# A change to a kernel

A Trainium2 kernel in raw Bass. Each change is traced through the code before it is run; then its result is given, and at the end why.

## The inputs

From the reference program:

~~~python
kernel_name = 'mk_gnn_preln_d2_gnn_r8_59b4fa'
~~~

The reference program's inputs, by name, type and shape:

~~~text
x: float32 [6250, 128]
src: int32 [106250]
dst: int32 [106250]
edge_type_16: int32 [106250]
L0_gnn_W1: float32 [128, 128]
L0_gnn_b1: float32 [128]
L0_gnn_W2: float32 [128, 128]
L0_gnn_b2: float32 [128]
L1_gnn_edge_emb_W: float32 [16, 32]
L1_gnn_msg_W: float32 [128, 160]
L1_gnn_msg_b: float32 [128]
L1_gnn_upd_W: float32 [128, 128]
L1_gnn_upd_b: float32 [128]
L1_gnn_ln_g: float32 [128]
L1_gnn_ln_b: float32 [128]
~~~

## The kernel

This version passes the check below. Parts that the changes do not touch are left out, as marked.

~~~python
import concourse.bass as bass
from concourse import mybir
from contextlib import ExitStack
P = 128
C = 8
GE = C * P
GROUPS_STEP = 4
STEPS_MAIN = 13
BLOCK_C = GROUPS_STEP * C
GROUPS = 2 * STEPS_MAIN * GROUPS_STEP
def gnn_program(nc, N, x, src, dst, first_dst, etype_cols, etype, W1T, b1, W2T, b2, embT, msgWT, msg_b,
                updWT, upd_b, ln_g, ln_b, out):
    fp32 = mybir.dt.float32
    fp16 = mybir.dt.float16
    bf16 = mybir.dt.bfloat16
    i32 = mybir.dt.int32
    ALU = mybir.AluOpType
    ACT = mybir.ActivationFunctionType
# ... lines 19 to 24 stand in the diff
    FIRST_GROUP = B * GROUPS_STEP
    BLOCK_COLS = (B + 1) * BLOCK_C
# ... lines 27 to 36 stand in the diff
    EPS = 1e-5
    K3 = 3
    ctx = ExitStack()
    with ctx:
        def sb(name, shape, dt=fp32):
            return ctx.enter_context(nc.sbuf_tensor(name, shape, dt))
        def sem(name):
            return ctx.enter_context(nc.semaphore(name))
        def sems(name, n):
            return [sem(f"{name}{k}") for k in range(n)]
# ... lines 47 to 54 stand in the diff
        src_all = sb("src_all", [P, (GROUPS + 2) * C], i32)
        dst_all = sb("dst_all", [P, GROUPS * C], i32)
        base_all = sb("base_all", [P, GROUPS], i32)
# ... lines 58 to 67 stand in the diff
        far_w = sb("far_w", [P, C])
        fb_idx_cols = sb("fb_idx_cols", [P, C], i32)
        columns = sb("columns", [P, P])
        columns_b = sb("columns_b", [P, P], bf16)
        columns1_b = sb("columns1_b", [P, WIN_B], bf16)
        columns1_h = sb("columns1_h", [P, P], fp16)
        part_no = sb("part_no", [P, 1])
        part_i = sb("part_i", [K3 * TYPES, 2], i32)
        type_no = sb("type_no", [K3 * TYPES, 1])
        third = sb("third", [K3 * TYPES, 1])
        masks = sb("masks", [K3 * TYPES, K3])
        ones = sb("ones", [P, P])
# ... lines 80 to 86 left out
        wt = sb("wt", [ETD, F])
        wu = sb("wu", [P, F])
        emb = sb("emb", [ETD, K3, TYPES])
# ... lines 90 to 94 left out
        type_rows = sb("type_rows", [K3 * TYPES, F], bf16)
        idx = [sb(f"idx{s}", [P, C], i32) for s in range(2)]
        rows = [sb(f"rows{s}", [P, C, K3 * F], bf16) for s in range(2)]
        rows_f = [r[:, :, :].rearrange("p c f -> p (c f)")[:, 0:2 * GE].bitcast(fp32).rearrange("p (c f) -> p c f", f=F)
                  for r in rows]
# ... lines 100 to 107 stand in the diff
        xres = x_or_cnt[:, 0:TILES * F].rearrange("p (t f) -> p t f", f=F)
        htab = sb("htab", [P, TILES, K3 * F], bf16)
# ... lines 110 to 124 left out
        def carver(region):
            at = [0]
            def take(shape, dt=fp32, size=4):
                a, at[0] = carve(region, at[0], shape, dt, size)
                return a
# ... lines 130 to 136 stand in the diff
        mean_T = [take([P, n * P]) for _, n in HALVES]
        hslot = [take([P, n, F]) for _, n in HALVES]
# ... lines 139 to 142 left out
        region_b = sb("region_b", [P, 7500])
        take = carver(region_b)
        BC, T = BLOCK_C, TILES
        in_tile = take([P, T, BC], fp16, 2)
# ... lines 147 to 162 stand in the diff
        cnt_ps = [banks[:, 0, (2 * s + 1) * P:(2 * s + 2) * P] for s in range(2)]
# ... lines 164 to 174 stand in the diff
        edges_in = sem("edges_in")
        x_in = sem("x_in")
        weights_in = sem("weights_in")
        consts = sem("consts")
        cleared = sem("cleared")
# ... lines 180 to 187 stand in the diff
        hot_ready = sems("hot_ready", 4)
        summed = sems("summed", 4)
        types_loaded = sems("types_loaded", 4)
        types_hot_ready = sems("types_hot_ready", 4)
        types_done = sems("types_done", 4)
        pre_ready = sems("pre_ready", 4)
        msgs_ready = sems("msgs_ready", 4)
        added = sems("added", 5)
        counted = sems("counted", 5)
        src_loaded = sems("src_loaded", U)
        src_hot_ready = sem("src_hot_ready")
# ... lines 199 to 206 stand in the diff
        third_ready = sem("third_ready")
        in_tile_ready = sem("in_tile_ready")
        before_done = sem("before_done")
        coded_ready = sem("coded_ready")
        table_done = sem("table_done")
        code_f_ready = sem("code_f_ready")
# ... lines 213 to 228 left out
        mean_ready = sems("mean_ready", 2)
        post_done = sems("post_done", 2)
        post_read = sems("post_read", 2)
# ... lines 232 to 234 left out
        h_ready = sems("h_ready", 2)
        rest_h = sems("rest_h", 2)
        second_h = sems("second_h", 2)
        parts_ready = sems("parts_ready", 2)
# ... lines 239 to 245 stand in the diff
        stored = sems("stored", 2)
        out_stored = sems("out_stored", 2)
# ... lines 248 to 250 left out
        FB_ALL = GROUPS * WINDOWS
# ... lines 252 to 257 left out
        class Steps:
            def __init__(self, eng):
                self.eng, self.base, self.n = eng, 0, 0
            def done(self, ins):
                ins.then_inc(dve_step, 1)
                self.n += 1
            def wait(self):
                self.eng.wait_ge(dve_step, self.base + self.n)
# ... lines 266 to 273 left out
        class Count:
            def __init__(self, eng, layer, b, first, own=()):
                self.eng, self.layer, self.b, self.first = eng, layer, b, first
                self.K = b + layer * B
# ... lines 278 to 284 stand in the diff
                    return times * self.K + plus
                if (times, plus) not in self.have:
                    self.have[times, plus] = self.eng.snap(self.eng.to_reg(self.K * times + plus))
# ... lines 288 to 293 stand in the diff
                return self(times, 0)
        def tiles(i, h):
            t0, n = HALVES[h]
            return bass.ds(i * STEP + t0, n)
        def nodes(i, h):
# ... lines 299 to 305 stand in the diff
        def _(sp):
            sp.dma_start(src_all[:, 0:GROUPS * C], src).then_inc(edges_in, 16)
            sp.dma_start(src_all[:, GROUPS * C:], src[:, FIRST_GROUP * C:(FIRST_GROUP + 2) * C]).then_inc(edges_in, 16)
            sp.dma_start(dst_all[:, :], dst).then_inc(edges_in, 16)
            sp.dma_start(base_all[:, :], first_dst.partition_broadcast(P)).then_inc(edges_in, 16)
            sp.dma_start(far[:, 0:BLOCK_COLS].bitcast(i32), etype_cols[:, 0:BLOCK_COLS]).then_inc(edges_in, 16)
            sp.dma_start(xres, x_v).then_inc(x_in, 16)
            for to, w in ((w1, W1T), (w2, W2T), (wm, msgWT[0:F, :]), (wt, msgWT[F:F + ETD, :]), (wu, updWT)):
                sp.dma_start(to[:, :], w).then_inc(weights_in, 16)
# ... lines 315 to 349 left out
            for layer in range(LAYERS):
# ... lines 351 to 357 left out
                def step(b, first):
                    c = Count(sp, layer, b, first, [(32, 32)] if layer == 0 else [])
# ... lines 360 to 375 stand in the diff
                        if layer == 0 and u == 5:
                            store_codes(b + 1, b + 2)
                loop(sp, B, step, peel=layer != 1)
            sp.wait_ge(far_known, 1)
            with sp.If(sp.value_load(flag[0:1, 0:1], min_val=0, max_val=P) > 0):
                sp.wait_ge(added[4], LAYERS * B)
# ... lines 382 to 461 left out
        def _(act):
            def normalise(i, h, to, func, inp, k):
                t0, n = HALVES[h]
                for j in range(n):
                    t = bass.ds(i * STEP + (t0 + j), 1)
                    last = nc.scalar.activation(to[h][:, j:j + 1, :], inp(j, t), func,
                                                bias=nmr[k][:, t], scale=rstd[k][:, t])
                return last
# ... lines 470 to 473 left out
            def first_parts(i, h, layer, what, value):
                what.then_inc(h_ready[h], 1)
                act.wait_ge(h_ready[h], i * 2 + (layer * 2 * STEPS + 1))
                nc.scalar.activation(htab[:, tiles(i, h), part(0)], value[h], ACT.Copy).then_inc(h_ready[h], 1)
            x_tiles = lambda j, t: xres[:, t, :]
            act.wait_ge(consts, CONSTS)
            make_std(1)
            def first_rows(i, first):
                for h in range(2):
                    if not first:
                        act.wait_ge(rest_h[h], i)
                    first_parts(i, h, 0, normalise(i, h, hslot, ACT.Relu, x_tiles, 0), hslot)
# ... lines 486 to 505 stand in the diff
                            nc.scalar.activation(rows_f[gi % 2], rows_f[gi % 2], ACT.Relu).then_inc(msgs_ready[gi], 1)
                loop(act, B, step, peel=layer != 1)
                if layer == 2:
                    act.wait_ge(far_known, 1)
                    with act.If(act.value_load(flag[0:1, 0:1], min_val=0, max_val=P) > 0):
                        def fb_step(g, first):
                            act.wait_ge(fb_pre, g + 1)
                            nc.scalar.activation(rows_f[0], rows_f[0], ACT.Relu).then_inc(fb_msgs, 1)
# ... lines 514 to 532 left out
                if layer == 0:
                    loop(act, STEPS, layer0_rows)
                elif layer == 1:
                    make_std(2)
                    loop(act, STEPS, layer1_rows, peel=True)
            def input_again(i, first):
# ... lines 539 to 545 stand in the diff
                for h in range(2):
                    if not first:
                        act.wait_ge(scaled[h], i)
                    normalise(i, h, rslot, ACT.Identity, lambda j, t: hres[:, t, :], 2).then_inc(z_ready[h], 1)
            loop(act, STEPS, last_rows, peel=True)
        @block.tensor
        def _(pe):
            def mm(to, left, right, start=True, stop=True):
# ... lines 554 to 560 stand in the diff
                        last = mm(sum_ps[s], rows_f[s][:, c, :], hot[s][:, c, :], c == 0, c == C - 1)
                        continue
                    for k in range(K3):
                        last = mm(sum_ps[s], rows[s][:, c, part(k)], hot_b[s][:, c, :],
# ... lines 565 to 569 left out
            def type_rows_of_group(s):
                for c in range(C):
                    last = mm(type_ps[:, c, :], types_hot[s][:, c * P:(c + 1) * P], type_rows[:, :])
                return last
            def sort_before(n):
                pe.wait_ge(in_tile_ready, n)
                for c in range(BLOCK_C):
                    last = mm(before_ps, below[:, :], in_tile[:, :, c], c == 0, c == BLOCK_C - 1)
                last.then_inc(before_done, 1)
            def sort_table(n):
                pe.wait_ge(coded_ready, n)
                for c in range(BLOCK_C):
                    last = mm(table_ps, slot_hot[:, c, :], coded[:, :, c], c == 0, c == BLOCK_C - 1)
                last.then_inc(table_done, 1)
            def sort_turn(n, before):
                pe.wait_ge(consts, CONSTS)
                pe.wait_ge(code_f_ready, n)
                if before is not None:
                    pe.wait_ge(code_T_ready, before)
# ... lines 589 to 606 stand in the diff
                    last = mm(bsum_ps, picked[u % 2][:, j, part(k)], right, begin and k == 0, end and k == K3 - 1)
                return last
# ... lines 609 to 612 left out
            for layer in range(LAYERS):
                def unit(c, u):
                    if u < U:
                        pe.wait_ge(src_hot_ready, c.unit(u))
                    if u > 0:
                        pe.wait_ge(dst_hot_ready, c.unit(u - 1))
                    if u == 1 and not c.none:
                        pe.wait_ge(added[4], c.before())
                    if layer == 2:
# ... lines 622 to 651 stand in the diff
                            pe.wait_ge(types_hot_ready[gi], b + 1)
                            if gi > 0 or not first:
# ... lines 654 to 674 left out
                        else:
                            pe.wait_ge(gathered[gi], c.here(16 * C))
# ... lines 677 to 681 left out
                    pe.wait_ge(parts_ready[h], (layer + 1) * STEPS)
# ... lines 683 to 689 stand in the diff
                    def fb_group(g, first):
# ... lines 691 to 693 left out
                        def fb_window(w, first):
                            if layer == 2:
                                pe.wait_ge(fb_msgs, g + 1)
                            else:
                                pe.wait_ge(fb_gathered, g * (16 * C) + 16 * C * (layer * GROUPS + 1))
# ... lines 699 to 704 left out
                def node_products(h, left, weight, bias, bias_left):
                    for j in range(HALVES[h][1]):
                        at = slice(j * P, (j + 1) * P)
                        mm(post_ps[h][:, j, :], left[h][:, at], weight[:, :], True, False)
                        last = mm(post_ps[h][:, j, :], bias_left(h, at), rows_b[0:1, bias, :], False, True)
# ... lines 710 to 739 left out
        def _(dve):
            steps = Steps(dve)
            V = nc.vector
            def chained(*instructions):
                for make in instructions:
                    steps.done(make())
                    steps.wait()
# ... lines 747 to 784 left out
            steps.done(V.tensor_tensor(per_group(rel), per_group(dst_all),
                                       base_all[:, :].unsqueeze(2).broadcast_to([P, GROUPS, C]), ALU.subtract))
            int_a, int_b = region_b[:, 0:BLOCK_COLS].bitcast(i32), region_b[:, BLOCK_COLS:2 * BLOCK_COLS].bitcast(i32)
# ... lines 788 to 803 stand in the diff
            flat = lambda a: a.rearrange("p t c -> p (t c)")
# ... lines 805 to 810 left out
            def sort_ranks(b, n):
                dve.wait_ge(before_done, n)
                steps.wait()
                chained(lambda: V.tensor_tensor(prod, seen, before_ps.unsqueeze(2).broadcast_to([P, T, BC]), ALU.add),
                        lambda: V.tensor_tensor(prod, prod, in_tile, ALU.mult),
# ... lines 816 to 840 stand in the diff
            def x_stats(i, first):
# ... lines 842 to 849 left out
            chained(lambda: V.tensor_single_scalar(part_i[:, 1:2], part_i[:, 0:1], 4, op=ALU.arith_shift_right),
                    lambda: V.tensor_copy(third[:, :], part_i[:, 1:2]),
                    lambda: V.tensor_single_scalar(part_i[:, 1:2], part_i[:, 0:1], TYPES - 1, op=ALU.bitwise_and),
                    lambda: V.tensor_copy(type_no[:, :], part_i[:, 1:2]))
# ... lines 854 to 860 stand in the diff
                    lambda: V.tensor_copy(type_p[:, 1, :], type_f[:, 0, :]),
                    lambda: V.tensor_tensor(type_p[:, 2, :], type_f[:, 0, :], type_p[:, 1, :], ALU.subtract),
# ... lines 863 to 865 left out
            V.scalar_tensor_tensor(out=type_rows[:, :], in0=type_p[:, 2, :], scalar=masks[:, 2:3], in1=type_f[:, 1, :],
                                   op0=ALU.mult, op1=ALU.add).then_inc(type_rows_ready, 1)
# ... lines 868 to 871 left out
            def make_hot(layer, s, cols):
                to = hot[s][:, :, :] if layer == 2 else hot_b[s]
# ... lines 874 to 878 left out
            for layer in range(LAYERS):
                for h in range(2):
                    if layer > 0:
                        dve.wait_ge(mean_ready[h], layer * 2 * STEPS)
# ... lines 883 to 909 stand in the diff
                        before = c.before() if n == 0 else c.here()
                        window = bass.ds(base, size)
                        if not (c.none and n == 0):
                            dve.wait_ge(added[n - 1], before)
                        V.tensor_tensor(agg[:, window], agg[:, window], ps, ALU.add).then_inc(added[n], 1)
                        if layer == 0:
                            if not (c.none and n == 0):
                                dve.wait_ge(counted[n - 1], before)
                            V.tensor_tensor(cnt[:, window], cnt[:, window], cps, ALU.add).then_inc(counted[n], 1)
# ... lines 919 to 940 left out
                    for u in range(U):
# ... lines 942 to 945 left out
                        if layer == 2:
# ... lines 947 to 961 stand in the diff
                            if u == 0:
# ... lines 963 to 976 left out
                    dve.wait_ge(unit_summed, c.unit(U - 1))
# ... lines 978 to 982 left out
                dve.wait_ge(added[4], (layer + 1) * B)
# ... lines 984 to 989 stand in the diff
                    for at, size in halves:
                        steps.done(V.scalar_tensor_tensor(out=far[:, at], in0=rel[:, at], scalar=float(size - 1),
# ... lines 992 to 1005 stand in the diff
                with dve.If(far_n > 0):
                    ADDS = 3 * WINDOWS + 1
                    def fb_group(g, first):
                        V.tensor_copy(fb_idx_cols[:, :], src_all[:, bass.ds(g * C, C)]).then_inc(fb_idx, 1)
# ... lines 1010 to 1012 left out
                        dve.wait_ge(fb_gathered, g * (16 * C) + 16 * C * (layer * GROUPS + 1))
# ... lines 1014 to 1017 left out
                        def fb_window(w, first):
                            at = g * WINDOWS + w + (layer * FB_ALL + 1)
# ... lines 1020 to 1033 left out
                def post(i, first):
                    for h, (_, n) in enumerate(HALVES):
# ... lines 1036 to 1050 left out
                        V.tensor_tensor(mean_T[h], agg[:, at], rinv[h], ALU.mult).then_inc(mean_ready[h], 1)
                        if layer < 2:
                            V.tensor_single_scalar(has_in[h], rinv[h][0:1, :], 0.0, op=ALU.is_gt).then_inc(mean_ready[h], 1)
# ... lines 1054 to 1056 left out
                    to = xres if layer == 1 else hres
                    dve.wait_ge(x_in, 32)
# ... lines 1059 to 1065 stand in the diff
                        steps.done(tile_stats(to, i, h))
                if layer == 0:
# ... lines 1068 to 1098 left out
    N, F = a["x"].shape
# ... lines 1100 to 1131 left out
~~~

## The check

Each version is built for the chip and then run in the instruction-level simulator with its race detector on. The run must end, and the outputs must be finite and agree with the reference within bounds. A version can fail by a data race, a semaphore race, a deadlock, NaN or inf, wrong values, a read of memory that it has not written, or a refusal by the build. The simulator fills memory that was never written with NaN and refuses most reads of bytes that still belong to an earlier tile.

## Change 1, to the kernel above

~~~diff
--- before.py
+++ after.py
@@ -19,6 +19,8 @@
     AX = mybir.AxisListType
     F = x.shape[1]
     TILES = x.shape[0] // P
+    SPILL = 3
+    BUCKETS = TILES + SPILL
     ETD, TYPES = embT.shape
     LAYERS = 3
     B = STEPS_MAIN
@@ -27,10 +29,14 @@
     WIN_G, WIN_B = P, 2 * P
     WINDOWS = TILES + 1
     COLS = WINDOWS * P + P
-    U, J = 7, 7
-    assert U * J == TILES and N + WIN_G <= COLS and N - 1 + WIN_B <= COLS
-    SLOT = [0, 1, 0, 1, 0, 1, 2]
-    PRED = [4, 5, 0, 1, 2, 3, 6]
+    UNITS = []
+    while sum(map(len, UNITS)) < BUCKETS:
+        at = sum(map(len, UNITS))
+        UNITS.append(range(at, at + (7 if len(UNITS) < 4 else 6)))
+    U, J = len(UNITS), 7
+    R = 13
+    assert sum(map(len, UNITS)) == BUCKETS == 4 * R and U % 2 == 0
+    assert N + WIN_G <= COLS and N - 1 + WIN_B <= COLS
     HALVES = ((0, 4), (4, 3))
     STEP = 7
     STEPS = TILES // STEP
@@ -47,8 +53,8 @@
         tab = [nc.dram_tensor(f"table{k}", (TILES * P, F if k == 2 else K3 * F), fp32 if k == 2 else bf16,
                               kind="Internal").ap() for k in range(LAYERS)]
         tab_v = [t.rearrange("(t p) f -> p t f", p=P) for t in tab]
-        src_tab = nc.dram_tensor("src_tab", (B + 1, TILES, P), bf16, kind="Internal").ap()
-        type_tab = nc.dram_tensor("type_tab", (B + 1, TILES, P), bf16, kind="Internal").ap()
+        src_tab = nc.dram_tensor("src_tab", (B + 1, BUCKETS, P), bf16, kind="Internal").ap()
+        type_tab = nc.dram_tensor("type_tab", (B + 1, BUCKETS, P), bf16, kind="Internal").ap()
         rinv_tab = nc.dram_tensor("rinv_tab", (1, TILES * P), fp32, kind="Internal").ap()
         x_v = x.rearrange("(t p) f -> p t f", p=P)
         out_v = out.rearrange("(t p) f -> p t f", p=P)
@@ -58,10 +64,10 @@
         rel = sb("rel", [P, GROUPS * C])
         far = sb("far", [P, GROUPS * C])
         tile_no = sb("tile_no", [P, BLOCK_COLS], fp16)
-        code_a = sb("code_a", [P, BLOCK_COLS], fp16)
-        code_b = sb("code_b", [P, BLOCK_COLS], fp16)
+        codes = sb("codes", [P, 2, BLOCK_COLS], fp16)
+        first_tile = sb("first_tile", [P, GROUPS], i32)
         rank1 = sb("rank1", [P, BLOCK_COLS])
-        slot_dst = sb("slot_dst", [P, (B + 1) * TILES])
+        slot_dst = sb("slot_dst", [P, (B + 1) * BUCKETS])
         far_max = sb("far_max", [P, 1])
         far_one = sb("far_one", [P, 1])
         flag = sb("flag", [1, 1], i32)
@@ -100,8 +106,8 @@
         hot = [sb(f"hot{s}", [P, C, P]) for s in range(2)]
         hot_b = [h[:, :, :].rearrange("p c f -> p (c f)").bitcast(bf16)[:, 0:GE].rearrange("p (c f) -> p c f", f=P)
                  for h in hot]
-        src_in = [sb(f"src_in{s}", [P, J * P], bf16) for s in range(3)]
-        src_hot = [sb(f"src_hot{s}", [P, J * P], bf16) for s in range(3)]
+        src_in = [sb(f"src_in{s}", [P, J * P], bf16) for s in range(2)]
+        src_hot = [sb(f"src_hot{s}", [P, J * P], bf16) for s in range(2)]
         agg = sb("agg", [P, COLS])
         x_or_cnt = sb("x_or_cnt", [P, COLS])
         cnt = x_or_cnt[:, :]
@@ -130,7 +136,7 @@
             return take
         region_a = sb("region_a", [P, 6300])
         take = carver(region_a)
-        dst_hot = [take([P, J, WIN_B], bf16, 2) for _ in range(3)]
+        dst_hot = [take([P, J, WIN_B], bf16, 2) for _ in range(2)]
         picked = [take([P, J, K3 * F], bf16, 2) for _ in range(2)]
         rest = take([P, J, F])
         take = carver(region_a)
@@ -147,16 +153,18 @@
         seen = take([P, T, BC], fp16, 2)
         prod = take([P, T, BC], fp16, 2)
         scan_mask = take([P, T, BC], fp16, 2)
-        coded = take([P, 2 * T, BC], fp16, 2)
+        coded = take([P, 2 * BUCKETS, BC], fp16, 2)
         slot_hot = take([P, BC, P], fp16, 2)
-        code_i = take([P, 3 * T], i32)
-        code_f = take([P, 2, T])
-        code_T = take([T, 2 * P], bf16, 2)
+        code_i = take([P, 3 * BUCKETS], i32)
+        code_f = take([P, 2, BUCKETS])
+        code_T = take([BUCKETS, 2 * P], bf16, 2)
+        sort_small = take([P, 4, BC])
+        split_codes = [take([P, 2, BC], fp16, 2) for _ in range(2)]
         take = carver(region_b)
         types_in = [take([K3 * TYPES, GE], i32) for _ in range(2)]
         types_hot = [take([K3 * TYPES, GE], bf16, 2) for _ in range(2)]
-        btypes_in = [take([K3 * TYPES, J * P], bf16, 2) for _ in range(3)]
-        btypes_hot = [take([K3 * TYPES, J * P], bf16, 2) for _ in range(3)]
+        btypes_in = [take([K3 * TYPES, J * P], bf16, 2) for _ in range(2)]
+        btypes_hot = [take([K3 * TYPES, J * P], bf16, 2) for _ in range(2)]
         tile_cols = sb("tile_cols", [P, T], fp16)
         banks = ctx.enter_context(nc.psum_tensor("banks", [P, 8, 512], fp32))
         sum_ps = [banks[:, 0, 2 * s * P:(2 * s + 1) * P] for s in range(2)]
@@ -164,11 +172,11 @@
         bsum_ps = banks[:, 2, 0:WIN_B]
         bcnt_ps = banks[:, 1, 0:WIN_B]
         before_ps = banks[:, 3, 0:T]
-        table_ps = banks[:, 3, 64:64 + 2 * T]
-        code_T_ps = banks[0:T, 3, 256:512]
+        table_ps = banks[:, 3, 64:64 + 2 * BUCKETS]
+        code_T_ps = banks[0:BUCKETS, 3, 256:512]
         pick_ps = [banks[:, 4 + k, 0:K3 * F] for k in range(4)]
         type_ps = banks[:, 4:6, :].rearrange("p b (c f) -> p (b c) f", f=F)
-        pick3_ps = [banks[:, 6 + h, 0:n * F].rearrange("p (t f) -> p t f", f=F) for h, (_, n) in enumerate(HALVES)]
+        pick3_ps = [banks[:, 6 + h, :].rearrange("p (t f) -> p t f", f=F) for h in range(2)]
         post_ps = [banks[:, 4 + h, :].rearrange("p (t f) -> p t f", f=F) for h in range(2)]
         tr_ps = [banks[:, 6 + h, :] for h in range(2)]
         setup_ps = banks[:, 7, :]
@@ -180,8 +188,7 @@
         dve_step = sem("dve_step")
         far_ready = sem("far_ready")
         far_known = sem("far_known")
-        type_prod = sem("type_prod")
-        far_counted = sem("far_counted")
+        setup_done = sem("setup_done")
         type_rows_ready = sem("type_rows_ready")
         idx_ready = sems("idx_ready", 4)
         gathered = sems("gathered", 4)
@@ -199,8 +206,8 @@
         dst_hot_ready = sem("dst_hot_ready")
         unit_picked = sem("unit_picked")
         unit_summed = sem("unit_summed")
-        pick_done = sems("pick_done", J)
-        pick_read = sems("pick_read", J)
+        pick_done = sems("pick_done", R)
+        pick_read = sems("pick_read", R)
         first_ready = sem("first_ready")
         rest_ready = sem("rest_ready")
         second_ready = sem("second_ready")
@@ -239,7 +246,6 @@
         tr_done = sems("tr_done", 2)
         tr_read = sems("tr_read", 2)
         y_done = sems("y_done", 2)
-        res_h = sems("res_h", 2)
         z_ready = sems("z_ready", 2)
         scaled = sems("scaled", 2)
         out_ready = sems("out_ready", 2)
@@ -278,7 +284,7 @@
                 self.have = {}
                 self.none = first and layer == 0
                 if not first:
-                    for times, plus in [(1, 0), (1, 1)] + [(U, k) for k in range(-2, U + 1)] + list(own):
+                    for times, plus in [(1, 0), (1, 1)] + [(U, k) for k in range(-1, U + 1)] + list(own):
                         self(times, plus)
             def __call__(self, times, plus):
                 if self.first:
@@ -288,6 +294,8 @@
                 return self.have[times, plus]
             def unit(self, u, last_step=False, since=0):
                 return self(U, u + 1 - (U if last_step else 0) - since * B * U)
+            def bucket(self, t):
+                return self(BUCKETS // R, t // R + 1)
             def here(self, times=1):
                 return self(times, times)
             def before(self, times=1):
@@ -299,7 +307,7 @@
             t0, n = HALVES[h]
             return bass.ds(i * (STEP * P) + t0 * P, n * P)
         part = lambda k: slice(k * F, (k + 1) * F)
-        GROUP_AFTER = (0, 2, 4, 6)
+        GROUP_AFTER = (1, 3, 5, 7)
         SORT_N = lambda c: c(1, 2)
         hres = htab[:, :, 0:2 * F].bitcast(fp32)
         @block.sync
@@ -360,16 +368,17 @@
                     for u in range(U):
                         if layer == 0:
                             sp.wait_ge(code_T_stored, c(32, 32))
-                        s, far_pred = SLOT[u], PRED[u] >= u
-                        if not (far_pred and c.none):
-                            sp.wait_ge(src_hot_ready, c.unit(PRED[u], far_pred))
-                        at = slice(u * J, (u + 1) * J)
-                        flat = lambda t: t[bass.ds(b, 1), at, :].rearrange("a t s -> a (t s)").broadcast_to
-                        sp.dma_start(src_in[s][:, :], flat(src_tab)([P, J * P])).then_inc(src_loaded[u], 16)
+                        if not (c.none and u < 2):
+                            sp.wait_ge(src_hot_ready, c.unit(u - 2))
+                        slots = len(UNITS[u]) * P
+                        flat = lambda t: t[bass.ds(b, 1), UNITS[u][0]:UNITS[u][-1] + 1, :].rearrange("a t s -> a (t s)")\
+                            .broadcast_to
+                        sp.dma_start(src_in[u % 2][:, 0:slots], flat(src_tab)([P, slots])).then_inc(src_loaded[u], 16)
                         if layer == 2:
-                            sp.dma_start(btypes_in[s], flat(type_tab)([K3 * TYPES, J * P])).then_inc(src_loaded[u], 16)
-                        if layer == 2 and u in (0, 1, 2, 4):
-                            gi = (0, 1, 2, 4).index(u)
+                            sp.dma_start(btypes_in[u % 2][:, 0:slots], flat(type_tab)([K3 * TYPES, slots]))\
+                                .then_inc(src_loaded[u], 16)
+                        if layer == 2 and u % 2 == 0:
+                            gi = u // 2
                             if gi > 1 or not first:
                                 sp.wait_ge(types_hot_ready[(gi + 2) % 4], b if gi < 2 else b + 1)
                             load_types(types_in[gi % 2], b * GROUPS_STEP + (FIRST_GROUP + gi), types_loaded[gi])
@@ -486,20 +495,23 @@
             loop(act, STEPS, first_rows, peel=True)
             for layer in range(LAYERS):
                 def step(b, first):
-                    c = Count(act, layer, b, first, [(U, k - 2 * B * U) for k in range(U + 1)] if layer == 2 else [])
+                    c = Count(act, layer, b, first, [(U, k - 2 * B * U) for k in range(U + 1)] if layer == 2
+                              else [(BUCKETS // R, k) for k in range(BUCKETS // R + 1)])
                     for u in range(U):
                         if layer < 2:
-                            for j in range(J):
-                                act.wait_ge(pick_done[j], c.unit(u))
-                                nc.scalar.activation(picked[u % 2][:, j, :], pick_ps[(u * J + j) % 4], ACT.Copy)\
-                                    .then_inc(pick_read[j], 1)
+                            for j, t in enumerate(UNITS[u]):
+                                act.wait_ge(pick_done[t % R], c.bucket(t))
+                                nc.scalar.activation(picked[u % 2][:, j, :], pick_ps[t % 4], ACT.Copy)\
+                                    .then_inc(pick_read[t % R], 1)
                             continue
                         act.wait_ge(unit_picked, c.unit(u, since=2))
-                        for h, (j0, n) in enumerate(HALVES):
-                            last = nc.scalar.activation(picked[u % 2][:, j0:j0 + n, part(0)], pick3_ps[h], ACT.Relu)
+                        m = len(UNITS[u])
+                        for h, (j0, j1) in enumerate(((0, 4), (4, m))):
+                            last = nc.scalar.activation(picked[u % 2][:, j0:j1, part(0)], pick3_ps[h][:, 0:j1 - j0, :],
+                                                        ACT.Relu)
                         last.then_inc(first_ready, 1)
                         act.wait_ge(rest_ready, c.unit(u, since=2))
-                        nc.scalar.activation(picked[u % 2][:, :, part(1)], rest[:, :, :], ACT.Copy).then_inc(second_ready, 1)
+                        nc.scalar.activation(picked[u % 2][:, 0:m, part(1)], rest[:, 0:m, :], ACT.Copy).then_inc(second_ready, 1)
                         if u in GROUP_AFTER:
                             gi = GROUP_AFTER.index(u)
                             act.wait_ge(pre_ready[gi], b + 1)
@@ -539,7 +551,7 @@
                 for h in range(2):
                     if not first:
                         act.wait_ge(post_read[h], i + STEPS)
-                    normalise(i, h, hslot, ACT.Relu, x_tiles, 1).then_inc(res_h[h], 1)
+                    normalise(i, h, hslot, ACT.Relu, x_tiles, 1).then_inc(h_ready[h], 1)
             loop(act, STEPS, input_again, peel=True)
             make_std(3)
             def last_rows(i, first):
@@ -554,7 +566,7 @@
                 return nc.tensor.matmul(to, left, right, start=start, stop=stop)
             pe.wait_ge(weights_in, WEIGHT_LOADS)
             pe.wait_ge(consts, CONSTS)
-            mm(setup_ps[0:K3 * TYPES, 0:F], emb[:, :, :].rearrange("e k t -> e (k t)"), wt[:, :]).then_inc(type_prod, 1)
+            mm(setup_ps[0:K3 * TYPES, 0:F], emb[:, :, :].rearrange("e k t -> e (k t)"), wt[:, :]).then_inc(setup_done, 1)
             def window_sum(layer, s):
                 for c in range(C):
                     if layer == 2:
@@ -589,18 +601,20 @@
                 for k in range(2):
                     last = nc.tensor.transpose(code_T_ps[:, k * P:(k + 1) * P], code_f[:, k, :], ident[:, :])
                 last.then_inc(code_T_done, 1)
-            def pick(layer, u, j):
-                t, slots = u * J + j, slice(j * P, (j + 1) * P)
-                left = src_hot[SLOT[u]][:, slots]
+            def pick(layer, c, u, j):
+                t, slots = UNITS[u][j], slice(j * P, (j + 1) * P)
+                left = src_hot[u % 2][:, slots]
+                tile = t if t < TILES else bass.ds(c.first_tile + (t - TILES), 1)
                 if layer < 2:
-                    return mm(pick_ps[t % 4], left, htab[:, t, :])
+                    return mm(pick_ps[t % 4], left, htab[:, tile, :])
                 to = pick3_ps[j // 4][:, j % 4, :]
                 for k in range(K3):
-                    mm(to, left, htab[:, t, part(k)], k == 0, False)
-                return mm(to, btypes_hot[SLOT[u]][:, slots], type_rows[:, :], False, True)
+                    mm(to, left, htab[:, tile, part(k)], k == 0, False)
+                return mm(to, btypes_hot[u % 2][:, slots], type_rows[:, :], False, True)
             def slot_sum(layer, u, j):
-                begin, end = (u, j) == (0, 0), (u, j) == (U - 1, J - 1)
-                right = dst_hot[SLOT[u]][:, j, :]
+                t = UNITS[u][j]
+                begin, end = t == 0, t == BUCKETS - 1
+                right = dst_hot[u % 2][:, j, :]
                 if layer == 0:
                     mm(bcnt_ps, ones_b[:, :], right, begin, end)
                 for k in range(K3):
@@ -622,30 +636,34 @@
                         if u < U:
                             if not (c.first and u == 0):
                                 pe.wait_ge(rest_ready, c.unit(u - 1, since=2))
-                            for j in range(J):
-                                last = pick(layer, u, j)
+                            for j in range(len(UNITS[u])):
+                                last = pick(layer, c, u, j)
                             last.then_inc(unit_picked, 1)
                         if u > 0:
                             pe.wait_ge(third_ready, c.unit(u - 1, since=2))
-                            for j in range(J):
+                            for j in range(len(UNITS[u - 1])):
                                 last = slot_sum(layer, u - 1, j)
                             last.then_inc(unit_summed, 1)
                         return
                     for j in range(J):
-                        if u < U:
-                            t = u * J + j
-                            m = t - 4 if t >= 4 else [48, 45, 46, 47][t]
+                        if u < U and j < len(UNITS[u]):
+                            t = UNITS[u][j]
                             if t >= 4 or not c.none:
-                                pe.wait_ge(pick_read[m % J], c.unit(m // J, t < 4))
-                            pick(layer, u, j).then_inc(pick_done[j], 1)
-                        if u > 0:
-                            pe.wait_ge(pick_read[j], c.unit(u - 1))
+                                pe.wait_ge(pick_read[(t - 4) % R], c.bucket(t - 4))
+                            pick(layer, c, u, j).then_inc(pick_done[t % R], 1)
+                        if u > 0 and j < len(UNITS[u - 1]):
+                            t = UNITS[u - 1][j]
+                            pe.wait_ge(pick_read[t % R], c.bucket(t))
                             last = slot_sum(layer, u - 1, j)
                     if u > 0:
                         last.then_inc(unit_summed, 1)
                 def step(b, first):
-                    c = Count(pe, layer, b, first, [[(1, 2), (16 * C, 16 * C)], [(16 * C, 16 * C)],
+                    c = Count(pe, layer, b, first, [
+                        [(1, 2), (16 * C, 16 * C)] + [(BUCKETS // R, k) for k in range(BUCKETS // R + 1)],
+                        [(16 * C, 16 * C)] + [(BUCKETS // R, k) for k in range(BUCKETS // R + 1)],
                                                      [(U, k - 2 * B * U) for k in range(U + 1)]][layer])
+                    c.first_tile = pe.value_load(first_tile[0:1, bass.ds(b * GROUPS_STEP, 1)], min_val=0,
+                                                 max_val=TILES - SPILL)
                     for u in range(U):
                         gi = GROUP_AFTER.index(u) if u in GROUP_AFTER else None
                         if layer == 2 and gi is not None:
@@ -683,7 +701,7 @@
                 loop(pe, B, step, peel=layer != 1)
                 if layer == 0:
                     pe.wait_ge(far_ready, 1)
-                    mm(setup_ps[0:1, F:F + 1], far_one[:, 0:1], ones[:, 0:1]).then_inc(far_counted, 1)
+                    mm(setup_ps[0:1, F:F + 1], far_one[:, 0:1], ones[:, 0:1]).then_inc(setup_done, 1)
                     pe.wait_ge(far_known, 1)
                     far_n = pe.value_load(flag[0:1, 0:1], min_val=0, max_val=P)
                 with pe.If(far_n > 0):
@@ -788,16 +806,18 @@
             float_c = region_b[:, 2 * BLOCK_COLS:3 * BLOCK_COLS]
             types_i = far[:, 0:BLOCK_COLS].bitcast(i32)
             block_src, block_rel = src_all[:, 0:BLOCK_COLS], rel[:, 0:BLOCK_COLS]
-            chained(lambda: V.tensor_single_scalar(int_a, block_src, 7, op=ALU.arith_shift_right),
+            chained(lambda: V.tensor_single_scalar(first_tile[:, :], base_all[:, :], 7, op=ALU.arith_shift_right),
+                    lambda: V.tensor_single_scalar(first_tile[:, :], first_tile[:, :], TILES - SPILL, op=ALU.min),
+                    lambda: V.tensor_single_scalar(int_a, block_src, 7, op=ALU.arith_shift_right),
                     lambda: V.tensor_copy(tile_no[:, :], int_a),
                     lambda: V.tensor_single_scalar(int_a, block_src, P - 1, op=ALU.bitwise_and),
                     lambda: V.tensor_single_scalar(int_b, types_i, 7, op=ALU.logical_shift_left),
                     lambda: V.tensor_tensor(int_a, int_a, int_b, ALU.add),
-                    lambda: V.tensor_copy(code_a[:, :], int_a),
+                    lambda: V.tensor_copy(codes[:, 0, :], int_a),
                     lambda: V.tensor_single_scalar(float_c, block_rel, 0.0, op=ALU.is_ge),
                     lambda: V.scalar_tensor_tensor(out=float_c, in0=block_rel, scalar=float(WIN_B - 1), in1=float_c,
                                                    op0=ALU.is_le, op1=ALU.mult),
-                    lambda: V.scalar_tensor_tensor(out=code_b[:, :], in0=block_rel, scalar=1.0, in1=float_c,
+                    lambda: V.scalar_tensor_tensor(out=codes[:, 1, :], in0=block_rel, scalar=1.0, in1=float_c,
                                                    op0=ALU.add, op1=ALU.mult),
                     lambda: V.memset(scan_mask, 1.0),
                     lambda: V.memset(scan_mask[:, :, 0:1], 0.0))
@@ -816,25 +836,42 @@
                         lambda: V.tensor_reduce(out=rank1[:, bass.ds(b * BC, BC)], in_=prod.rearrange("p t c -> p c t"),
                                                 axis=AX.X, op=ALU.add))
             def sort_codes(b, n):
-                for k, code in enumerate((code_a, code_b)):
-                    V.tensor_tensor(coded[:, k * T:(k + 1) * T, :], in_tile,
-                                    code[:, bass.ds(b * BC, BC)].unsqueeze(1).broadcast_to([P, T, BC]), ALU.mult)
+                rank = rank1[:, bass.ds(b * BC, BC)]
+                near, beyond, spill, slot = (sort_small[:, k, :] for k in range(4))
+                two = lambda a: a.unsqueeze(1).broadcast_to([P, 2, BC])
+                steps.done(V.tensor_single_scalar(near, rank, float(P), op=ALU.is_le))
+                steps.done(V.tensor_single_scalar(beyond, rank, float(P), op=ALU.is_gt))
+                steps.wait()
+                steps.done(V.scalar_tensor_tensor(out=spill, in0=rank, scalar=float(2 * P), in1=beyond,
+                                                  op0=ALU.is_le, op1=ALU.mult))
+                steps.done(V.tensor_tensor(split_codes[0], codes[:, :, bass.ds(b * BC, BC)], two(near), ALU.mult))
+                steps.wait()
+                steps.done(V.tensor_tensor(split_codes[1], codes[:, :, bass.ds(b * BC, BC)], two(spill), ALU.mult))
+                steps.done(V.scalar_tensor_tensor(out=slot, in0=spill, scalar=float(-P), in1=rank,
+                                                  op0=ALU.mult, op1=ALU.add))
+                steps.wait()
+                own = dve.value_load(first_tile[0:1, bass.ds(b * GROUPS_STEP, 1)], min_val=0, max_val=TILES - SPILL)
+                for k in range(2):
+                    for at, m, code, tiles_of in ((k * BUCKETS, T, split_codes[0], in_tile),
+                                                  (k * BUCKETS + T, SPILL, split_codes[1], in_tile[:, bass.ds(own, SPILL), :])):
+                        V.tensor_tensor(coded[:, at:at + m, :], tiles_of,
+                                        code[:, k, :].unsqueeze(1).broadcast_to([P, m, BC]), ALU.mult)
                 V.tensor_tensor(slot_hot, columns1_h[:, :].unsqueeze(1).broadcast_to([P, BC, P]),
-                                rank1[:, bass.ds(b * BC, BC)].unsqueeze(2).broadcast_to([P, BC, P]), ALU.is_equal)\
-                    .then_inc(coded_ready, 1)
+                                slot.unsqueeze(2).broadcast_to([P, BC, P]), ALU.is_equal).then_inc(coded_ready, 1)
             def sort_slots(b, n):
                 dve.wait_ge(table_done, n)
-                steps.done(V.tensor_copy(slot_dst[:, bass.ds(b * T, T)], table_ps[:, T:2 * T]))
-                chained(lambda: V.tensor_copy(code_i[:, 0:T], table_ps[:, 0:T]),
-                        lambda: V.tensor_single_scalar(code_i[:, T:2 * T], code_i[:, 0:T], P - 1, op=ALU.bitwise_and),
-                        lambda: V.tensor_single_scalar(code_i[:, 2 * T:3 * T], code_i[:, 0:T], 7, op=ALU.arith_shift_right))
-                V.tensor_copy(code_f, code_i[:, T:3 * T].rearrange("p (k t) -> p k t", k=2)).then_inc(code_f_ready, 1)
+                M = BUCKETS
+                steps.done(V.tensor_copy(slot_dst[:, bass.ds(b * M, M)], table_ps[:, M:2 * M]))
+                chained(lambda: V.tensor_copy(code_i[:, 0:M], table_ps[:, 0:M]),
+                        lambda: V.tensor_single_scalar(code_i[:, M:2 * M], code_i[:, 0:M], P - 1, op=ALU.bitwise_and),
+                        lambda: V.tensor_single_scalar(code_i[:, 2 * M:3 * M], code_i[:, 0:M], 7, op=ALU.arith_shift_right))
+                V.tensor_copy(code_f, code_i[:, M:3 * M].rearrange("p (k t) -> p k t", k=2)).then_inc(code_f_ready, 1)
             def sort_turned(b, n, stored_before):
                 dve.wait_ge(code_T_done, n)
                 if stored_before is not None:
                     dve.wait_ge(code_T_stored, stored_before)
                 V.tensor_copy(code_T, code_T_ps).then_inc(code_T_ready, 1)
-            SORT_STEPS = 1 + 3 + 4
+            SORT_STEPS = 1 + 3 + 6 + 4
             dve.wait_ge(consts, CONSTS)
             sort_tiles(0, 1)
             dve.wait_ge(x_in, 16)
@@ -854,7 +891,7 @@
             for k in range(K3):
                 steps.done(V.tensor_single_scalar(masks[:, k:k + 1], third[:, :], float(k), op=ALU.is_equal))
             sort_turned(0, 1, None)
-            dve.wait_ge(type_prod, 1)
+            dve.wait_ge(setup_done, 1)
             product = setup_ps[0:K3 * TYPES, 0:F]
             chained(lambda: V.tensor_copy(type_p[:, 0, :], product),
                     lambda: V.tensor_tensor(type_f[:, 0, :], product, type_p[:, 0, :], ALU.subtract),
@@ -883,27 +920,27 @@
                 chained(lambda: V.memset(agg[:, :], 0.0))
                 def main(b, first):
                     c = Count(dve, layer, b, first, [(16, 16), (16 * C, 16 * C)] + [
-                        [(1, 2), (32, 32)], [], [(32, 32 - 2 * B * 16)] + [(U, k - 2 * B * U) for k in range(-2, U + 1)]][layer])
+                        [(1, 2), (32, 32)] + [(BUCKETS // R, k) for k in range(BUCKETS // R + 1)],
+                        [(BUCKETS // R, k) for k in range(BUCKETS // R + 1)], [(32, 32 - 2 * B * 16)] + [(U, k - 2 * B * U) for k in range(-1, U + 1)]][layer])
                     def source_hot(u):
                         dve.wait_ge(src_loaded[u], c.here(16) if layer < 2 else c(32, 32 - 2 * B * 16))
-                        s, far_pred = SLOT[u], PRED[u] >= u
-                        if not (far_pred and c.none):
-                            p = PRED[u]
-                            if layer == 2 and not (far_pred and first):
-                                dve.wait_ge(unit_picked, c.unit(p, far_pred, since=2))
-                            elif layer < 2:
-                                dve.wait_ge(pick_done[J - 1], c.unit(p, far_pred))
+                        s, m = u % 2, len(UNITS[u])
+                        if layer == 2 and not (first and u < 2):
+                            dve.wait_ge(unit_picked, c.unit(u - 2, since=2))
+                        elif layer < 2 and not (c.none and u < 2):
+                            t = UNITS[u - 2][-1] - (0 if u >= 2 else BUCKETS)
+                            dve.wait_ge(pick_done[t % R], c.bucket(t))
                         if layer == 2:
-                            V.tensor_scalar(btypes_hot[s], btypes_in[s], type_no[:, 0:1], None, ALU.is_equal)
-                        V.tensor_scalar(src_hot[s][:, :], src_in[s][:, :], part_no[:, 0:1], None, ALU.is_equal)\
+                            V.tensor_scalar(btypes_hot[s][:, 0:m * P], btypes_in[s][:, 0:m * P], type_no[:, 0:1], None,
+                                            ALU.is_equal)
+                        V.tensor_scalar(src_hot[s][:, 0:m * P], src_in[s][:, 0:m * P], part_no[:, 0:1], None, ALU.is_equal)\
                             .then_inc(src_hot_ready, 1)
                     def destination_hot(u):
-                        s, far_pred = SLOT[u], PRED[u] >= u
-                        if not (far_pred and c.none):
-                            dve.wait_ge(unit_summed, c.unit(PRED[u], far_pred))
-                        for j in range(J):
-                            last = V.tensor_scalar(dst_hot[s][:, j, :], columns1_b[:, :],
-                                                   slot_dst[:, bass.ds(b * T + (u * J + j), 1)], None, ALU.is_equal)
+                        if not (c.none and u < 2):
+                            dve.wait_ge(unit_summed, c.unit(u - 2))
+                        for j, t in enumerate(UNITS[u]):
+                            last = V.tensor_scalar(dst_hot[u % 2][:, j, :], columns1_b[:, :],
+                                                   slot_dst[:, bass.ds(b * BUCKETS + t, 1)], None, ALU.is_equal)
                         last.then_inc(dst_hot_ready, 1)
                     def window_add(n, at, size, ps, cps):
                         base = dve.value_load(base_all[0:1, bass.ds(at, 1)], min_val=0, max_val=N)
@@ -947,15 +984,16 @@
                             dve.wait_ge(first_ready, c.unit(u, since=2))
                             if not (first and u == 0):
                                 dve.wait_ge(third_ready, c.unit(u - 1, since=2))
-                            for h, (j0, n) in enumerate(HALVES):
-                                last = V.scalar_tensor_tensor(out=rest[:, j0:j0 + n, :], in0=pick3_ps[h], scalar=0.0,
-                                                              in1=picked[u % 2][:, j0:j0 + n, part(0)],
+                            m = len(UNITS[u])
+                            for h, (j0, j1) in enumerate(((0, 4), (4, m))):
+                                last = V.scalar_tensor_tensor(out=rest[:, j0:j1, :], in0=pick3_ps[h][:, 0:j1 - j0, :],
+                                                              scalar=0.0, in1=picked[u % 2][:, j0:j1, part(0)],
                                                               op0=ALU.max, op1=ALU.subtract)
                             last.then_inc(rest_ready, 1)
                         destination_hot(u)
                         if layer == 2:
                             dve.wait_ge(second_ready, c.unit(u, since=2))
-                            V.tensor_tensor(picked[u % 2][:, :, part(2)], rest[:, :, :], picked[u % 2][:, :, part(1)],
+                            V.tensor_tensor(picked[u % 2][:, 0:m, part(2)], rest[:, 0:m, :], picked[u % 2][:, 0:m, part(1)],
                                             ALU.subtract).then_inc(third_ready, 1)
                         if layer == 0:
                             n = SORT_N(c)
@@ -984,6 +1022,7 @@
                 dve.wait_ge(counted[4], B)
                 if layer == 0:
                     mask = region_b[:, 0:GROUPS * C]
+                    spare = region_b[:, GROUPS * C:GROUPS * C + B * BC]
                     halves = ((slice(0, B * BC), WIN_B), (slice(B * BC, GROUPS * C), WIN_G))
                     steps.wait()
                     chained(lambda: V.tensor_single_scalar(mask, rel[:, :], 0.0, op=ALU.is_lt))
@@ -992,14 +1031,25 @@
                                                           in1=mask[:, at], op0=ALU.is_gt, op1=ALU.max))
                     steps.wait()
                     at = halves[0][0]
-                    chained(lambda: V.scalar_tensor_tensor(out=far[:, at], in0=rank1[:, at], scalar=float(P),
+                    own = mask[:, at].rearrange("p (g c) -> p g c", c=C)
+                    in_block = lambda a: a[:, at]
+                    chained(lambda: V.scalar_tensor_tensor(out=far[:, at], in0=rank1[:, at], scalar=float(2 * P),
                                                            in1=far[:, at], op0=ALU.is_gt, op1=ALU.max),
+                            lambda: V.tensor_tensor(own, in_block(tile_no).rearrange("p (g c) -> p g c", c=C),
+                                                    first_tile[:, 0:B * GROUPS_STEP].unsqueeze(2)
+                                                    .broadcast_to([P, B * GROUPS_STEP, C]), ALU.subtract),
+                            lambda: V.tensor_single_scalar(spare, mask[:, at], 0.0, op=ALU.is_lt),
+                            lambda: V.scalar_tensor_tensor(out=spare, in0=mask[:, at], scalar=float(SPILL - 1), in1=spare,
+                                                           op0=ALU.is_gt, op1=ALU.max),
+                            lambda: V.scalar_tensor_tensor(out=spare, in0=rank1[:, at], scalar=float(P), in1=spare,
+                                                           op0=ALU.is_gt, op1=ALU.mult),
+                            lambda: V.tensor_tensor(far[:, at], far[:, at], spare, ALU.max),
                             lambda: V.scalar_tensor_tensor(out=mask, in0=dst_all[:, :], scalar=1.0, in1=far[:, :],
                                                            op0=ALU.add, op1=ALU.mult),
                             lambda: V.tensor_single_scalar(far[:, :], mask, -1.0, op=ALU.add),
                             lambda: V.reduce_max(far_max[:, :], far[:, :], axis=AX.X))
                     V.tensor_single_scalar(far_one[:, :], far_max[:, :], 0.0, op=ALU.is_ge).then_inc(far_ready, 1)
-                    dve.wait_ge(far_counted, 1)
+                    dve.wait_ge(setup_done, 2)
                     V.tensor_copy(flag[0:1, 0:1], setup_ps[0:1, F:F + 1]).then_inc(far_known, 1)
                     dve.wait_ge(far_known, 1)
                     far_n = dve.value_load(flag[0:1, 0:1], min_val=0, max_val=P)
@@ -1059,7 +1109,7 @@
                     for h, (_, n) in enumerate(HALVES):
                         dve.wait_ge(post_done[h], i + (layer * STEPS + 1))
                         if layer == 2:
-                            dve.wait_ge(res_h[h], i + 1)
+                            dve.wait_ge(h_ready[h], i + (6 * STEPS + 1))
                         V.tensor_tensor(to[:, tiles(i, h), :], post_ps[h][:, 0:n, :],
                                         xres[:, tiles(i, h), :] if layer == 1 else hslot[h], ALU.add).then_inc(post_read[h], 1)
                         dve.wait_ge(post_read[h], i + ((layer - 1) * STEPS + 1))
~~~

### Trace

1. Hunks in order.
- Constants: SPILL, BUCKETS, UNITS, R. SLOT/PRED are gone.
- DRAM src_tab/type_tab get BUCKETS rows.
- SBUF: codes replaces code_a/code_b, first_tile is new, slot_dst widens, src_in/src_hot go from 3 to 2.
- region_a: dst_hot goes from 3 to 2. region_b: wider coded, code_i and code_f, code_T on more partitions; new sort_small and split_codes; btypes buffers from 3 to 2.
- PSUM: table_ps, code_T_ps, pick3_ps.
- Semaphores: type_prod and far_counted become setup_done; pick_done/pick_read have 13 each; res_h folds into h_ready.
- Count: snap list and bucket(). GROUP_AFTER becomes (1,3,5,7).
- SP loads, ACT copies, PE pick/slot_sum with a register tile, DVE sort_codes/sort_slots, SORT_STEPS, source_hot/destination_hot, layer-2 splits, far test.

2. Constants. TILES is 49 by the old assert, so BUCKETS = 52. UNITS has lengths 7,7,7,7,6,6,6,6 with starts 0,7,14,21,28,34,40,46. U = 8 and 4·13 = 52, so the assert holds.

3. Space in region_b, in floats. Four 784s give 3136; coded 104·32/2 = 1664 → 4800; slot_hot 2048 → 6848; code_i 156 → 7004; code_f 104 → 7108; code_T 128 → 7236; sort_small 128 → 7364; split_codes 2·32 → 7428. That is below 7500. The layer-2 carve shrinks. Outside the regions, src_in and src_hot give back 3584 bytes per partition, while first_tile adds 416 and slot_dst 168.

4. PSUM. table_ps covers columns 64..167 of bank 3 and before_ps 0..48; code_T_ps starts at 256. Transposing code_f[:, k, :] (128×52) gives 52 partitions, matching `banks[0:BUCKETS, 3, 256:512]`. pick3_ps holds four F=128 tiles per bank in banks 6 and 7, and type_ps is in 4 and 5. No overlap.

5. Semaphore number: src_loaded +1, pick pairs +12, setup −1, res_h −2, so +10. The printed lists suggest a total under the 256 on the core, of which some are reserved, though some declarations are left out.

6. Bucket counts. pick_done[k] rises 4 per step, at t = k, k+13, k+26, k+39. `c.bucket(t)` is 4K + t//13 + 1.
- t=0, K=0: `t >= 4 or not c.none` skips the wait.
- t=4: pick_read[0] ≥ 1, set by t=0, same bank.
- t=0, K=5: t−4 = −4, index 9, threshold 20; bucket 48 is the fourth on index 9, and 48%4 = 0 is the same bank.
- t=51: reads index 47%13 = 8, threshold 4K+4; buckets 8, 21, 34, 47 give that.

7. Does double buffering lose a guard? src_in[u%2]: SP waits unit(u−2). For u=0 that is 8K−1, where unit 6 of the last step is the (8K−1)th increment; for u=1 it is 8K, unit 7. src_hot: DVE waits on bucket 45 (index 6) or 51 (index 12) of the previous step, threshold 4K, the last pick of units 6 and 7. dst_hot: unit_summed(u−2). Each names the last user of the buffer.
In layer 2, first step, u<2 takes no wait. The readers were layer 1's picks, and DVE has passed `dve.wait_ge(unit_summed, c.unit(U - 1))` on later matmuls; the Trainium skill says matmuls complete in program order.

8. picked[u%2] on ACT: pick_done of unit u follows every slot_sum of unit u−2 on PE, by the same order. Unit 6 is summed in unit(7), before the next step's unit 0. In PE's mixed loop at u=4 (6 buckets, previous 7), j=6 runs slot_sum only, so `last` is a slot_sum when unit_summed is raised. At u=8 only slot_sum runs. Begin and end are t=0 and t=51.

9. Could the new order deadlock? Old PRED for u=2..5 was already u−2, so units 2 to 5 keep their dependences. Unit 6 now depends on unit 4, which is earlier. PE's unit u needs src_hot(u) and dst_hot(u−1), so a source_hot(u+2) waiting for pick(u) still resolves. SP stores codes after u=5 as before; DVE must produce code_T_ready before source_hot(6), as previously. In layer 2 SP loads types at u=0,2,4,6, and gi=2 and 3 wait for hot types 0 and 1, wanted at u=1 and 3. DVE lines that build them are left out; the printed waits close no cycle.

10. since=2 values: b=0, K=26: u−2 at u=2 gives 8·26+1−208 = 1. The snap lists cover −1..8 on DVE and 0..8 on PE and ACT. Layer-2 src_loaded: 32·26+32−416 = 448 = 26·16+32.

11. first_tile: DVE writes it with chained waits before tile_no, and PE loads it at the step start. The layer-0 prologue sort (left out) would have PE past in_tile_ready; DVE's own load follows its step waits. Range is 0..46, so tile +2 = 48 is within 49, as is `in_tile[:, bass.ds(own, SPILL), :]`. At b+1 = 13 the column is 52 of 104. `htab[:, tile, :]` has shape [P,1,384] against a [P,384] output: element counts agree, though whether the builder insists on rank is not shown.

12. Spill algebra. rank 100: near 1, spill 0, slot 100, coded in the T part. rank 200: near 0, spill 1, slot 72, T part zero, spill part coded if the tile is within own..own+2. rank 300: both codes zero, slot 300 matches no column. Codes stay at most 2047, exact in fp16. Every value read is behind a steps.wait; six done calls match the 6 in `1 + 3 + 6 + 4`.

13. Does the far test agree with the sort? The sort uses first_tile[b·4], the far test first_tile per group. A differing tile inside a block would double-count or drop edges. But rel is taken against base_all per group, and codes[:, 1] sends rel for the whole block into one 256-wide bsum_ps added at one base; already in the passing code this needs equal bases across a block. The two tests then agree. Rank > 256, or rank > 128 outside the three tiles, becomes far; the rest is summed once.

14. spare is floats 832..1247, over the old in_tile tail no longer used and seen, which DVE alone uses in the printed lines; mask already covered in_tile at this point. far reads rank1, tile_no and first_tile, all long written.

15. setup_done: PE raises it to 1 and later 2; DVE waits for 1, then 2, one incrementer. h_ready: first_parts adds 2 per trip, and its threshold `i * 2 + (layer * 2 * STEPS + 1)` for layers 0..2 ends at 6·STEPS; input_again adds one, so i + 6·STEPS + 1 is exact. Both increments are from ACT.

16. Layer-2 splits (0,4),(4,m) with m = 7 or 6 write and read the same j ranges of rest and picked; slot_sum reads only len(UNITS[u−1]) entries, so no unwritten tail is touched.

17. Weighing: no fault follows from the printed lines. The riskiest new access is the PE read of htab at a register tile from first_tile, closed by `max_val=TILES - SPILL` and the min in DVE's setup; residual doubt lies in the operand rank and left-out DVE placement. The forecast is a pass.

Verdict before the run: it passes the check (chance of passing: 77 in 100).

### Result

The version failed with a data race.

~~~text
RaceCondition: Single-core race (core 0)
READ(region_a) without proper synchronization with prior op WRITE(region_a) which is Activation instruction #1887, but this READ is only synchronized with Activation instructions through #1886.
Prior Instruction I-2656 : ACT Activation out=[dt.float32@region_a_set+896:[[6300, 128], [1, 128]]] in=[dt.float32@x_or_cnt_set:[[6528, 128], [1, 128]], dt.float32@nmr1_set:[[49, 128], [1, 1]], dt.float32@rstd1_set:[[49, 128], [1, 1]], 0] func=ActivationFunctionType.Relu 
Current Instruction I-6333 :  PE Matmult wait:S[third_ready]>=R[PE_PE_tmp_5791_snap_5793] out=[dt.float32@banks_set+1024:[[4096, 128], [1, 256]]] in=[dt.bfloat16@region_a_set+1792:[[12600, 128], [1, 256]], dt.bfloat16@region_a_set+6272:[[12600, 128], [1, 128]]] start_tensor_calc=False stop_tensor_calc=False tile_size=(128, 128) tile_position=(0, 0) 
~~~

## Trying a fix

The ACT write is a Relu into float 896 of region_a, read from the first tile of x_or_cnt with nmr1: tile 0 of `hslot[0]`, written likely by the peeled trip of `input_again`, which waits for nothing. The PE matmul reads bf16 1792, which is float 896: `dst_hot[1][:, 0, :]`, with `picked[1]` at 2·1792 + 2688 = 6272. Its register threshold on third_ready places it in a looped step of layer 2. Both `hslot` buffers span floats 896 to 1791, exactly `dst_hot[1]`. The old last unit, 6, used `dst_hot[2]`; now `dst_hot[u % 2]` gives unit 7 `dst_hot[1]`, and ACT finishes that unit's copies before PE's `slot_sum` of it in `unit(c, U)`. ACT must wait for the last unit_summed, LAYERS * B * U. Waiting before `input_again` keeps the two buffers; no other printed unguarded write shows this slip.

~~~diff
--- before.py
+++ after.py
@@ -553,4 +553,5 @@
                         act.wait_ge(post_read[h], i + STEPS)
                     normalise(i, h, hslot, ACT.Relu, x_tiles, 1).then_inc(h_ready[h], 1)
+            act.wait_ge(unit_summed, LAYERS * B * U)
             loop(act, STEPS, input_again, peel=True)
             make_std(3)
~~~

unit_summed rises once per unit, so 3·13·8 = 312 is reached only by PE's last `slot_sum` in layer 2, after every read of `dst_hot[1]`. ACT has by then issued second_ready and msgs_ready for that step, so PE and DVE can reach the count without the later ACT work, and no cycle closes. No space or semaphore is added. The remaining risk is a second fault hidden behind this one, in the left-out users of region_a or the final rows. Chance of passing: 82 in 100.

The patched version passed the check.

The run confirms that ordering the start of `input_again` after PE's last unit sum is enough for the check; the patched version was not run on a chip. The message gives the ACT write by its number and operands, not by its loop; that a wait placed just before `input_again` clears the race bears out the try's reading of it as that loop's write. The patch cures the fault: the awaited count is raised by the last reader itself. It keeps the change's rotations of two buffers where there were three.

## Why change 1 failed

The rule, from the message and the code: before ACT reuses bytes of `region_a` under another name, PE's last read of them has to be ordered before that write. The Trainium skill says that engines synchronise only through semaphores, so a chip could be harmed too: if ACT wrote first, activations would replace one-hot columns.

Before the change, the last unit's `dst_hot` lay in floats 1792 to 2687, outside `hslot`. Slot 1 was last read for unit 5, in the same `unit` call as the picks of unit 6.

The trace in hindsight. Step 7 went wrong. For `dst_hot` it asked only whether the next `destination_hot` waits for the last reader, and it concluded "Each names the last user of the buffer". That holds among the `dst_hot` writers, but ACT also writes those bytes as `hslot`. Step 3 added up `region_b` and never laid out `region_a`, whose `dst_hot` list the diff shortens.

The printed lines were enough to raise the hazard, though some ACT lines before `input_again` are left out and only the run shows that they do not order it: the second `take = carver(region_a)`, the sizes of `mean_T` and `hslot`, and an `input_again` that waits only `if not first`. Step 8 followed `picked` from unit to unit and likewise did not look past the end of the layer. Step 15 visited `input_again` but only counted its semaphore. In it, the count of `h_ready` ends at 6·STEPS, while the last threshold of `first_parts` is 6·STEPS − 1; that slip changes nothing here.

Step 14 is also false in its layout: `in_tile` ends at float 783, so `spare`, 832 to 1247, lies wholly in `seen`, and `mask` covers the start of `seen` as well. That did not cause this result.

To carry over. When a rotation of buffers in an overlaid region loses a slot, lay out both carvings in bytes and find which slot the last unit now uses. Then check that each write of the other carving to those bytes is ordered after their last reader, by a wait of its own or through an earlier one.
